# A change to a kernel

A Trainium2 kernel in raw Bass. Each change is traced through the code before it is run; then its result is given, and at the end why.

## The inputs

From the reference program:

~~~python
kernel_name = 'mk_gnn_resnorm_d4_gnn_r16_14e615'
~~~

The reference program's inputs, by name, type and shape:

~~~text
x: float32 [3125, 128]
src: int32 [53125]
dst: int32 [53125]
edge_attr_64: float32 [53125, 64]
edge_type_4: int32 [53125]
edge_weight: float32 [53125]
node_type_3: int32 [3125]
L0_gnn_W_R: float32 [4, 256, 128]
L0_gnn_b_R: float32 [4, 128]
L0_gnn_W_Q: float32 [4, 128, 128]
L0_gnn_b_Q: float32 [4, 128]
L0_gnn_W_K: float32 [4, 128, 128]
L0_gnn_b_K: float32 [4, 128]
L0_gnn_W_V: float32 [4, 128, 128]
L0_gnn_b_V: float32 [4, 128]
L0_gnn_a_w: float32 [256, 1]
L0_gnn_a_b: float32 [1]
L1_gnn_W1: float32 [320, 128]
L1_gnn_b1: float32 [128]
L1_gnn_W2: float32 [128, 128]
L1_gnn_b2: float32 [128]
L1_gnn_Wn: float32 [128, 128]
L1_gnn_bn: float32 [128]
L1_gnn_gamma: float32 [128]
L1_gnn_beta: float32 [128]
L2_gnn_global_context: float32 [64]
L2_gnn_Wk: float32 [3, 128, 128]
L2_gnn_Wq: float32 [3, 128, 128]
L2_gnn_Wv: float32 [3, 128, 128]
L2_gnn_rel_att: float32 [8, 16, 16]
L2_gnn_rel_msg: float32 [8, 16, 16]
L2_gnn_rel_pri: float32 [8]
L2_gnn_Wa: float32 [3, 128, 128]
L2_gnn_skip: float32 [3]
L2_gnn_ln_g: float32 [128]
L2_gnn_ln_b: float32 [128]
L2_gnn_film_w: float32 [64, 256]
L2_gnn_film_b: float32 [256]
~~~

## The kernel

This version passes the check below. Parts that the changes do not touch are left out, as marked.

~~~python
from contextlib import ExitStack
import concourse.bass as bass
from concourse import mybir
from concourse.alu_op_type import AluOpType as ALU
ACT = mybir.ActivationFunctionType
AX = mybir.AxisListType
F32 = mybir.dt.float32
I32 = mybir.dt.int32
P = 128
N = 3125
D = 128
E = 53125
J = 4
GE = J * P
Q = -(-E // GE)
T = Q * J
R = 4
H, DH = 8, 16
NT = 3
# ... lines 20 to 25 left out
EPS = 1e-5
# ... lines 27 to 31 left out
KN = 5
GN = KN * P
NG = -(-N // GN)
# ... lines 35 to 37 left out
NODES = NG * GN
REACH = 64
# ... lines 40 to 46 left out
def build(nc, x, src, dst, edge_attr_64, edge_type_4, edge_weight, node_type_3,
# ... lines 48 to 61 left out
    msg_table = dram("msg_src_table", [NG * GN, D])
    msg_window = dram("msg_dst_table", [NODES + 4 * P, D])
# ... lines 64 to 72 left out
    def sb(name, shape, dt=F32):
        return top.enter_context(nc.sbuf_tensor(name, shape, dt))
    ident = sb("ident", [P, P])
# ... lines 76 to 82 left out
    through = sb("through", [H, Q + 2])
# ... lines 84 to 89 left out
    x_sb = sb("x_sb", [P, NG, KN, D])
# ... lines 91 to 94 left out
    def lay_out(src_t, w_t, near_t, part_t):
        with ExitStack() as ctx:
            def tmp(name, shape, dt=F32):
                return ctx.enter_context(nc.sbuf_tensor(name, shape, dt))
            def sem(name):
                return ctx.enter_context(nc.semaphore(name))
# ... lines 101 to 115 left out
            zeros_set, edges_in, pads_in, made, shifted, based, numbers, keyed, linked, near, turned, copied, stored = (sem(n) for n in
                ("zeros_set", "edges_in", "pads_in", "made", "shifted", "based", "numbers", "keyed", "linked", "near", "turned", "copied", "stored"))
            beside, tops_turned, joined, reached = (sem(n) for n in ("beside", "tops_turned", "joined", "reached"))
# ... lines 119 to 125 left out
            with nc.Block() as block:
# ... lines 127 to 190 left out
                def _(dve):
# ... lines 192 to 206 left out
                    dve.tensor_tensor(tiles(dl_s), tiles(dst_s), tiles(dst_s)[:, :, 0:1].to_broadcast([Q, J, P]),
                                      ALU.subtract).then_inc(keyed, 1)
# ... lines 209 to 217 left out
                    dve.tensor_scalar(shift[:, 1:2], near_s[:, GE - 1:GE], LAST, -1.0, ALU.subtract, ALU.mult).then_inc(near, 1)
# ... lines 219 to 241 left out
                    dve.tensor_scalar(pen[:, :], same[:, :], 1.0, BIG, ALU.subtract, ALU.mult).then_inc(linked, 1)
                    dve.wait_ge(tops_turned, 1)
                    dve.tensor_copy(rows[:, :, :], ps_row).then_inc(joined, 1)
                    dve.memset(cont[:, :], 0.0).then_inc(joined, 1)
                    dve.memset(through[:, :], 0.0).then_inc(joined, 1)
                    dve.tensor_reduce(reach[:, :], ps_top, AX.X, ALU.max).then_inc(reached, 1)
                    dve.wait_ge(joined, 3)
                    dve.tensor_tensor(cont[:, 1:Q], rows[:, 0, 1:Q], rows[:, 1, 0:Q - 1], ALU.is_equal).then_inc(joined, 1)
                    dve.tensor_tensor(through[:, 1:Q + 1], rows[:, 0, :], rows[:, 1, :], ALU.is_equal).then_inc(joined, 1)
                    dve.wait_ge(reached, 1)
                    for g in range(NG - 1):
                        dve.tensor_scalar(late[:, g:g + 1], rows[0:1, 0, READY[g] + 1:READY[g] + 2], float(GN * (g + 1)), float(GE), ALU.is_lt, ALU.mult).then_inc(reached, 1)
                        dve.tensor_scalar(late[:, NG + g:NG + g + 1], rows[0:1, 0, SAFE[g]:SAFE[g] + 1], float(GN * (g + 1) - REACH), float(GE), ALU.is_gt, ALU.mult).then_inc(reached, 1)
                    dve.tensor_copy(late[:, NG - 1:NG], reach[:, 1:2]).then_inc(reached, 1)
                    dve.wait_ge(reached, 2 * NG)
                    dve.tensor_reduce(spread[:, :], late[:, :], AX.X, ALU.max).then_inc(reached, 1)
                    dve.tensor_copy(wide[:, 0:2], reach[:, :]).then_inc(reached, 1)
                    dve.wait_ge(reached, 2 * NG + 1)
                    dve.tensor_copy(wide[:, 3:4], spread[:, :]).then_inc(reached, 1)
                    dve.scalar_tensor_tensor(out=wide[:, 2:3], in0=reach[:, 0:1], scalar=float(REACH // NEAR), in1=reach[:, 1:2],
                                             op0=ALU.mult, op1=ALU.max).then_inc(reached, 1)
                    dve.scalar_tensor_tensor(out=wide[:, 5:6], in0=reach[:, 0:1], scalar=float(REACH // NEAR), in1=spread[:, :],
                                             op0=ALU.mult, op1=ALU.max).then_inc(reached, 1)
# ... lines 265 to 275 left out
                def _(pe):
# ... lines 277 to 296 left out
                    pe.transpose(ps_top[:, 1, :], far_s[:, :], ident[0:Q, 0:Q]).then_inc(tops_turned, 1)
# ... lines 298 to 306 left out
    def scope(ctx, tag, slots=2):
        taken = []
        def sem(name):
            taken.append(nc.alloc_semaphore(f"{tag}_{name}"))
            return taken[-1]
# ... lines 312 to 315 left out
        return (lambda name, shape, dt=F32: ctx.enter_context(nc.sbuf_tensor(f"{tag}_{name}", shape, dt)),
                lambda name, shape: ctx.enter_context(nc.psum_tensor(f"{tag}_{name}", shape, F32)),
                sem,
                lambda name, n=slots: [sem(f"{name}{s}") for s in range(n)])
# ... lines 320 to 357 left out
    def hold(eng, semaphore, count):
        if not (isinstance(count, int) and count <= 0):
            eng.wait_ge(semaphore, count)
    def node_rows(table, g):
        return table[g * GN:(g + 1) * GN, :].rearrange("(a k) f -> a (k f)", k=KN)
    def of_nodes(sums, g, k, step=1, r=0):
        first = (g * GN + k) * step + r
        return sums[:, first:first + (P - 1) * KN * step + 1:KN * step]
    def clear_pads(sp, tables, zeros, stored):
        for table in tables:
            for a in range(NODES, table.shape[0], P):
                sp.dma_start(table[a:a + P, :], zeros[:, :]).then_inc(stored, 16)
    def rel_tables(u_cols, agg, share, parts, by_edge):
        with ExitStack() as ctx:
            tmp, psum, sem, pair = scope(ctx, "t0")
# ... lines 373 to 384 left out
            xg, xt = tmp("xg", [P, 2, KN, D]), tmp("xt", [P, 2, KN, D])
# ... lines 386 to 389 left out
            tables_in, scores_in, turned, xt_ready, up_mm, low_mm, up_out, low_out, dots, u_mm, filled, cleared, zeroed, pads_st = (
                sem(n) for n in ("tables_in", "scores_in", "turned", "xt_ready", "up_mm", "low_mm", "up_out", "low_out", "dots",
                                 "u_mm", "filled", "cleared", "zeroed", "pads_st"))
            x_in, up_st, low_st = pair("x_in"), pair("up_st"), pair("low_st")
            with nc.Block() as block:
                @block.sync
                def _(sp):
                    def load(g):
                        hold(sp, turned, g - 1)
                        sp.dma_start(xg[:, g % 2, :, :].rearrange("p k f -> p (k f)"), node_rows(x_pad, g)).then_inc(x_in[g % 2], 16)
# ... lines 400 to 430 left out
                def _(pool):
# ... lines 432 to 438 left out
                    pool.memset(agg[:, :], 0.0).then_inc(cleared, 1)
                    pool.memset(share[:, :], 0.0).then_inc(cleared, 1)
                    pool.memset(parts[:, :, :], 0.0).then_inc(cleared, 1)
                @block.tensor
                def _(pe):
                    pe.wait_ge(tables_in, 16 * 3)
                    def turn(g):
                        pe.wait_ge(x_in[g % 2], 16 * (g // 2 + 1))
# ... lines 447 to 450 left out
                    def project(g):
                        pe.wait_ge(xt_ready, g + 1)
                        for k in range(KN):
                            at = KN * g + k
                            hold(pe, up_out, at - 1)
                            pe.matmul(ps_up[at % 2][:, :], xt[:, g % 2, k, :], w_up[:, :, :].rearrange("f r g -> f (r g)"), start=True, stop=True).then_inc(up_mm, 1)
                            hold(pe, low_out, at - 1)
                            pe.matmul(ps_low[at % 2][:, :], xt[:, g % 2, k, :], w_low[:, :, :].rearrange("f r g -> f (r g)"), start=True, stop=True).then_inc(low_mm, 1)
# ... lines 459 to 467 left out
                def _(act):
                    def copy_x(g):
                        act.wait_ge(turned, g + 1)
                        hold(act, low_mm, KN * (g - 1))
                        act.copy(xt[:, g % 2, :, :], ps_x[:, 0:KN, :]).then_inc(xt_ready, 1)
                    copy_x(0)
                    for g in range(NG):
# ... lines 475 to 477 left out
                        for k in range(KN):
                            at = KN * g + k
                            act.wait_ge(up_mm, at + 1)
                            act.copy(up[:, g % 2, k, :, 0:D], ps_up[at % 2][:, :].rearrange("p (r f) -> p r f", f=D)).then_inc(up_out, 1)
                @block.vector
                def _(dve):
# ... lines 484 to 490 left out
                    dve.tensor_reduce(of_type[:, :], ident[0:CROWS, 0:CROWS].rearrange("p (r i) -> p r i", i=CH), AX.X, ALU.add).then_inc(dots, 1)
# ... lines 492 to 511 left out
    def stats_of(dve, rows, stats, mean_var, var_eps, stat, aggr, eps, count):
# ... lines 513 to 516 left out
        for k in range(KN):
            st = dve.bn_aggr(mean_var[:, k, :], stats[:, k, :])
        st.then_inc(aggr, 1)
        dve.wait_ge(aggr, count)
        dve.tensor_scalar(var_eps[:, :], mean_var[:, :, 1], EPS, None, ALU.add).then_inc(eps, 1)
    def rel_layer(u_cols, agg, share, parts):
        with ExitStack() as ctx:
            tmp, psum, sem, pair = scope(ctx, "e0")
            GS, SLOTS, WS, KS, SS, AHEAD = 6, CH + 8, 3, 2, 2, CH + 8
            gathered = tmp("gathered", [P, GS, J, 2 * D])
# ... lines 527 to 540 left out
            ps_r = [psum(f"ps_r{s}", [P, J, D]) for s in range(3)]
            ps_a = [psum(f"ps_a{s}", [P, 512]) for s in range(2)]
# ... lines 543 to 547 left out
            wv, bv, w_tab = tmp("wv", [P, R, D]), tmp("bv", [J * R, D]), tmp("w_tab", [P, 2 * D])
            h_joint = tmp("h_joint", [Q, D])
            h, y, rows = tmp("h", [P, KN, D]), tmp("y", [P, KN, D]), tmp("rows", [P, 2, KN, D])
            flat_h, flat_y = h[:, :, :].rearrange("p k f -> p (k f)"), y[:, :, :].rearrange("p k f -> p (k f)")
            stats, mean_var = tmp("stats", [P, KN, 6]), tmp("mean_var", [P, KN, 2])
            var_eps, root, inverse = (tmp(n, [P, KN]) for n in ("var_eps", "root", "inverse"))
            at_node = rows[0:Q, 0, :, :].rearrange("q k f -> q (k f)")
            xt = h
# ... lines 556 to 560 left out
            ps_n = psum("ps_n", [P, 2, 512])
            flat_n = ps_n[:, :, :].rearrange("p b f -> p (b f)")
            tiles_n = flat_n[:, 0:KN * D].rearrange("p (k f) -> p k f", f=D)
            SHARE = J * TCOLS * R
            src_in, keys_in, win_in = pair("src_in", GS), pair("keys_in", KS), pair("win_in", WS)
            links_in, cleared, set_up = sem("links_in"), sem("cleared"), sem("set_up")
            ends_laid, ends_mm, ends_out, linked, step, j_exped, weights_mm, at_nodes, joint_mm, joint_out = (sem(n) for n in
                ("ends_laid", "ends_mm", "ends_out", "linked", "step", "j_exped", "weights_mm", "at_nodes", "joint_mm", "joint_out"))
            weights_in, h_mm, negated, elu_exped, elu, with_x, stat, aggr, eps, rooted, flipped, normed = (sem(n) for n in
                ("weights_in", "h_mm", "negated", "elu_exped", "elu", "with_x", "stat", "aggr", "eps", "rooted", "flipped", "normed"))
            x_in = [sem(f"x_in{g}") for g in range(NG)]
            turned, xt_ready, tab_mm, rows_out, stored = (sem(n) for n in ("turned", "xt_ready", "tab_mm", "rows_out", "stored"))
            JOIN, PARTS, N_WEIGHTS = 15, 13, 3 + J
            pairs = [(0, 2), (2, 4), (4, KN)]
            flat = lambda a: a.rearrange("r q n -> r (q n)")
            spread_made, expanded, joined, shaped, scaled, reduced = (sem(n) for n in
                ("spread_made", "expanded", "joined", "shaped", "scaled", "reduced"))
            repeated, rows_turned, leaned, soft, exped, back_turned, attn_ready = (sem(n) for n in
                ("repeated", "rows_turned", "leaned", "soft", "exped", "back_turned", "attn_ready"))
            bounded, inverted = sem("bounded"), sem("inverted")
# ... lines 581 to 586 stand in the diff
                steps, at = {}, -1
                for g in range(NG):
                    at = max(at + 1, CH * ((reached(g, early) - 1) // CH + 1) + 10)
# ... lines 590 to 598 stand in the diff
                    hold(pool, reduced, q - GS + 1)
                    hold(pool, expanded, q)
                    pool.nop(nofuse=True)
                    for j in range(J):
                        pool.indirect_dma_start(gathered[:, q % GS, j, :], None, rel_table,
                                                bass.IndirectOffsetOnAxis(ap=rel_idx[:, q * J + j:q * J + j + 1], axis=0)).then_inc(src_in[q % GS], 16)
            def sync_program(sp, nw, early):
# ... lines 606 to 620 left out
                def store(g):
                    sp.wait_ge(rows_out, 3 * (g + 1))
                    sp.dma_start(node_rows(msg_table, g), rows[:, 0, :, :].rearrange("p k f -> p (k f)")).then_inc(stored, 16)
                    sp.dma_start(node_rows(msg_window, g), rows[:, 1, :, :].rearrange("p k f -> p (k f)")).then_inc(stored, 16)
                links(0)
                late = {}
                for t, g, part in turns(early):
                    if part == PARTS - 1:
# ... lines 629 to 635 left out
                    if t == 2:
                        sp.dma_start(wv[:, :, :], L0_gnn_W_V.rearrange("r f g -> f r g")).then_inc(weights_in, 16)
                        for j in range(J):
                            sp.dma_start(bv[j * R:(j + 1) * R, :], L0_gnn_b_V).then_inc(weights_in, 16)
                        sp.dma_start(w_tab[:, 0:D], L1_gnn_W1[0:D, :]).then_inc(weights_in, 16)
                        sp.dma_start(w_tab[:, D:2 * D], L1_gnn_W1[D:2 * D, :]).then_inc(weights_in, 16)
                    if 4 <= t < 4 + NG:
# ... lines 643 to 648 stand in the diff
                    for w in range(nw):
                        at = nw * q + w
                        pe.wait_ge(win_in[at % WS], 16 * J * (at // WS + 1))
                        pe.wait_ge(spread_made, at + 1)
                        if w == 0:
                            hold(pe, joined, q - 2)
                        for j in range(J):
                            mm = pe.matmul(ps_r[q % 3][:, j, :], spread[:, at % SS, j * P:(j + 1) * P], window[:, at % WS, j, :],
                                           start=(w == 0 and (nw == 1 or j == 0)), stop=(w == nw - 1), skip_group_check=True)
                        mm.then_inc(expanded, 1)
                def total_up(p):
                    c, i = divmod(p, CH)
                    for w in range(nw):
                        at = nw * p + w
                        pe.wait_ge(marked, at + 1)
                        hold(pe, added, J * (at - 1))
                        hold(pe, shared, J * (at - 1))
                        hold(pe, parted, (at - 2) // nw + 1)
                        by_key = typed[:, at % 2, :, :, :].rearrange("p j n r -> p (j n r)")
                        for j in reversed(range(J)):
                            a, b = (j + 1) * TCOLS * R - P if j else 0, (j + 1) * TCOLS * R
                            pe.matmul(ps_a[at % 2][:, a:b], rel[:, p % SLOTS, j, :], by_key[:, a:b], start=True, stop=True, skip_group_check=True)
                        pe.matmul(ps_a[at % 2][0:J * R, SHARE:SHARE + J * TCOLS], attn[:, c % 2, i, :, :].rearrange("p j r -> p (j r)"),
                                  onehot[:, at % 2, :, :].rearrange("p j n -> p (j n)"), start=True, stop=True, skip_group_check=True).then_inc(summed, 1)
                def turn_rows(c):
# ... lines 674 to 677 left out
                    for j in range(J):
                        mm = pe.transpose(ps_s[:, j, :], a_rep[:, j, :, :].rearrange("p r i -> p (r i)"), ident[:, :])
                    mm.then_inc(rows_turned, 1)
                def columns(c):
                    pe.wait_ge(soft, SOFT * (c + 1))
                    hold(pe, attn_ready, c)
                    for to, frm in ((ps_b, ex), (ps_d, total)):
                        for j in range(J):
                            mm = pe.transpose(to[:, j, :], frm[:, j * P:(j + 1) * P], ident[0:CROWS, 0:CROWS])
# ... lines 687 to 693 left out
                def spread_weights(g):
                    W = reached(g, early)
                    pe.wait_ge(step, JOIN * g + 12)
                    hold(pe, rows_out, 3 * g)
                    for n in range(2):
                        for r in range(R):
                            mm = pe.matmul(ps_n[:, n, r * W:(r + 1) * W], ident[0:R, r:r + 1].to_broadcast([R, P]), most[:, 0:W, n],
                                           start=True, stop=True, skip_group_check=True)
                    mm.then_inc(weights_mm, 1)
                def joint(g):
                    W = reached(g, early)
                    pe.wait_ge(weights_in, 16 * N_WEIGHTS)
                    pe.wait_ge(step, JOIN * (g + 1))
                    for r in range(R):
                        pe.matmul(ps_n[0:W, 0, 0:D], flat_h[:, r * W:(r + 1) * W], wv[:, r, :], start=(r == 0), stop=False)
                    for n in range(2):
                        mm = pe.matmul(ps_n[0:W, 0, 0:D], most[:, 0:W, n], bv[0:R, :], start=False, stop=(n == 1))
                    mm.then_inc(joint_mm, 1)
                def sums(g, a):
                    W = reached(g, early)
                    pe.wait_ge(added, J * nw * W)
                    pe.wait_ge(shared, J * nw * W)
                    pe.wait_ge(at_nodes, g + 1)
                    pe.wait_ge(joint_out, g + 1)
                    for k in range(a, min(a + 2, KN)):
                        for r in range(R):
                            pe.matmul(tiles_n[:, k, :], of_nodes(agg, g, k, R, r), wv[:, r, :], start=(r == 0), stop=False, skip_group_check=True)
                        pe.matmul(tiles_n[:, k, :], of_nodes(share, g, k), bv[:, :], start=False, stop=False, skip_group_check=True)
                        mm = pe.matmul(tiles_n[:, k, :], at_node[0:W, k:k + (P - 1) * KN + 1:KN], h_joint[0:W, :], start=False, stop=True, skip_group_check=True)
                    mm.then_inc(h_mm, 1)
                def turn(g):
                    pe.wait_ge(normed, g + 1)
                    for k in range(KN):
                        mm = pe.transpose(tiles_n[:, k, :], x_sb[:, g, k, :], ident[:, :])
                    mm.then_inc(turned, 1)
                def tables(g, n):
                    pe.wait_ge(xt_ready, g + 1)
                    if n == 2:
                        pe.wait_ge(rows_out, 3 * g + 1)
                    a, b = pairs[n]
# ... lines 734 to 739 stand in the diff
                        expand(t)
                    if late == 0 and 1 <= c <= NCH:
                        turn_rows(c - 1)
                    if late == 3 and 1 <= c <= NCH:
                        columns(c - 1)
                    if 0 <= t - AHEAD < Q:
# ... lines 746 to 752 left out
                    if part in (5, 6, 7):
                        sums(g, 2 * (part - 5))
                    if part == 10:
                        turn(g)
                    if part == 11:
                        tables(g, 0)
# ... lines 759 to 764 stand in the diff
                    act.wait_ge(keys_in[q % KS], 16 * (q // KS + 1))
                    hold(act, spread_made, at)
                    hold(act, expanded, at - SS + 1)
                    act.activation(spread[:, at % SS, :], keys[:, q % KS, :], ACT.Abs, bias=key_lane[0:NEAR_KEYS, w:w + 1]).then_inc(parted_keys, 1)
                    act.wait_ge(parted_keys, at + 1)
                    act.activation(spread[:, at % SS, :], spread[:, at % SS, :], ACT.Relu, bias=1.0, scale=-1.0).then_inc(spread_made, 1)
                def mark_nodes(p, w):
# ... lines 772 to 774 left out
                    for j in range(J):
                        far = act.activation(distance[:, j, 0:n], marked_by, ACT.Abs, bias=tile_part_t[:, p * J + j:p * J + j + 1], scale=-1.0)
# ... lines 777 to 779 left out
                    act.activation(onehot[:, at % 2, :, 0:n], distance[:, :, 0:n], ACT.Relu, bias=1.0, scale=-1.0).then_inc(node_marked, 1)
                def reduce(q):
# ... lines 782 to 784 left out
                    for j in range(J):
                        rd = act.activation(gathered[:, q % GS, j, D:2 * D], gathered[:, q % GS, j, D:2 * D], ACT.Copy, accum_out=a_now[:, c % 2, j, i:i + 1])
# ... lines 787 to 791 left out
                def exponents(c):
                    act.wait_ge(soft, SOFT * c + 8)
                    act.activation(ex[:, :], ex[:, :], ACT.Exp, scale=-1.0).then_inc(exped, 1)
                def join_exponents(g):
                    W2 = 2 * reached(g, early)
                    act.wait_ge(step, JOIN * g + 6)
                    act.activation(j_run[:, 0:W2], j_run[:, 0:W2], ACT.Exp).then_inc(j_exped, 1)
                def take_joint(g):
                    W = reached(g, early)
                    act.wait_ge(joint_mm, g + 1)
                    hold(act, h_mm, 3 * g)
                    act.copy(h_joint[0:W, :], ps_n[0:W, 0, 0:D]).then_inc(joint_out, 1)
                def elu_part(g):
                    act.wait_ge(h_mm, 3 * (g + 1))
                    act.activation(h[:, :, :], tiles_n, ACT.Relu, scale=-1.0).then_inc(negated, 1)
                    act.wait_ge(negated, g + 1)
                    act.activation(h[:, :, :], h[:, :, :], ACT.Exp, scale=-1.0).then_inc(elu_exped, 1)
                def node_root(g):
                    act.wait_ge(eps, g + 1)
                    hold(act, flipped, g)
                    act.activation(root[:, :], var_eps[:, :], ACT.Sqrt).then_inc(rooted, 1)
                def copy_x(g):
                    act.wait_ge(turned, g + 1)
                    act.wait_ge(elu, g + 1)
                    act.copy(xt[:, :, :], tiles_n).then_inc(xt_ready, 1)
                def table_rows(g, n):
                    a, b = pairs[n]
                    if n == 0:
                        hold(act, stored, 32 * g)
# ... lines 821 to 826 stand in the diff
                    act.wait_ge(cleared, 1)
                for t, g, part in turns(early):
                    c, late = divmod(t - 3, CH)
                    p = t - AHEAD
                    if nw > 1 and t < Q:
                        for w in range(nw):
                            spread_out(t, w)
# ... lines 834 to 851 left out
                        elu_part(g)
                    if part == 8:
                        node_root(g)
                    if part == 10:
                        copy_x(g)
                    if part == 11:
                        table_rows(g, 0)
# ... lines 859 to 864 stand in the diff
                    dve.wait_ge(src_in[q % GS], 16 * J * (q // GS + 1))
                    hold(dve, summed, nw * (q - SLOTS + 1))
                    dve.tensor_tensor(rel[:, q % SLOTS, :, :], gathered[:, q % GS, :, 0:D], ps_r[q % 3][:, :, :], ALU.add).then_inc(joined, 1)
                def lean(q):
                    dve.wait_ge(joined, q + 1)
                    dve.scalar_tensor_tensor(out=rel[:, q % SLOTS, :, :], in0=rel[:, q % SLOTS, :, :], scalar=0.2, in1=rel[:, q % SLOTS, :, :],
                                             op0=ALU.mult, op1=ALU.max).then_inc(shaped, 1)
                def scale(q):
                    dve.wait_ge(shaped, q + 1)
                    dve.tensor_tensor(gathered[:, q % GS, :, D:2 * D], rel[:, q % SLOTS, :, :], gathered[:, q % GS, :, D:2 * D], ALU.mult).then_inc(scaled, 1)
# ... lines 875 to 882 left out
                def add(p, w, bases):
# ... lines 884 to 886 left out
                    for j in range(J):
                        to = bass.ds(bases[j] * R + w * NEAR_KEYS, NEAR_KEYS)
                        hold(dve, added, J * at + j)
                        dve.tensor_tensor(agg[:, to], agg[:, to], ps_a[at % 2][:, j * TCOLS * R:j * TCOLS * R + NEAR_KEYS], ALU.add).then_inc(added, 1)
                        to = bass.ds(bases[j] + w * NEAR, NEAR)
                        hold(dve, shared, J * at + j)
                        dve.scalar_tensor_tensor(out=share[:, to], in0=ps_a[at % 2][0:J * R, SHARE + j * TCOLS:SHARE + j * TCOLS + NEAR],
                                                 scalar=of_tile[:, j:j + 1], in1=share[:, to], op0=ALU.mult, op1=ALU.add).then_inc(shared, 1)
                    if w == 0:
                        strays = ps_a[at % 2][:, 0:SHARE].rearrange("p (j n r) -> p n r j", n=TCOLS, r=R)[:, NEAR:TCOLS, :, :]
                        dve.tensor_reduce(parts[:, 2 * p + 1:2 * p + 3, :], strays, AX.X, ALU.add).then_inc(parted, 1)
                def repeat(c):
# ... lines 899 to 905 left out
                    dve.tensor_scalar(mine[:, :], mine[:, :], 1.0, NEG, ALU.subtract, ALU.mult).then_inc(soft, 1)
# ... lines 907 to 913 left out
                def maxima(c):
# ... lines 915 to 922 left out
                    dve.scalar_tensor_tensor(out=ex[:, :], in0=total[:, :], scalar=-1e20, in1=ex[:, :], op0=ALU.max, op1=ALU.subtract).then_inc(soft, 1)
# ... lines 924 to 934 left out
                def shares(c):
# ... lines 936 to 938 left out
                    dve.reciprocal(sums_of[:, :, :], sums_of[:, :, :]).then_inc(inverted, 1)
# ... lines 940 to 950 left out
                def set_links():
# ... lines 952 to 960 left out
                    dve.tensor_scalar(gate[:, :], link[:, :], 1.0, BIG, ALU.subtract, ALU.mult).then_inc(linked, 1)
# ... lines 962 to 965 left out
                    dve.tensor_scalar(flat(absent[:, :, :]), flat(there[:, :, :]), 1.0, NEG, ALU.subtract, ALU.mult).then_inc(linked, 1)
                    dve.wait_ge(linked, 12)
                def join_maxima(g):
# ... lines 969 to 985 left out
                    dve.tensor_tensor(j_run[:, 0:W2], flat(most[:, 0:W, :]), j_total[:, 0:W2], ALU.subtract).then_inc(step, 1)
                def join_shares(g):
                    at = JOIN * g
                    W = reached(g, early)
# ... lines 990 to 999 left out
                    dve.reciprocal(j_run[:, 0:W2], j_total[:, 0:W2]).then_inc(step, 1)
                    dve.wait_ge(step, at + 11)
                    dve.tensor_tensor(most[:, 0:W, :], count[:, 0:W, :], j_run[:, 0:W2].rearrange("h (q n) -> h q n", n=2), ALU.mult).then_inc(step, 1)
                def join_scale(g):
                    at = JOIN * g
                    W = reached(g, early)
                    by_part = parts[:, 0:2 * W, :].rearrange("p (q n) r -> p n r q", n=2)
                    dve.wait_ge(weights_mm, g + 1)
                    dve.wait_ge(parted, W)
                    hold(dve, tab_mm, 3 * g)
                    hold(dve, normed, g)
                    dve.tensor_tensor(flat_y[:, 0:R * W].rearrange("p (r q) -> p r q", q=W), ps_n[:, 0, 0:R * W].rearrange("p (r q) -> p r q", q=W),
                                      by_part[:, 0, :, :], ALU.mult).then_inc(step, 1)
                    dve.tensor_tensor(flat_h[:, 0:R * W].rearrange("p (r q) -> p r q", q=W), ps_n[:, 1, 0:R * W].rearrange("p (r q) -> p r q", q=W),
# ... lines 1014 to 1016 left out
                    hold(dve, stored, 32 * g)
                    for n in range(2):
                        a = n * (GN // 2)
                        hot = dve.tensor_scalar(at_node[:, a:a + GN // 2], iota[0:Q, 0:GN // 2], float(g * GN + a), first_s[:, 0:1], ALU.add, ALU.is_equal)
                    hot.then_inc(at_nodes, 1)
                def add_up(g):
                    dve.wait_ge(elu_exped, g + 1)
                    dve.scalar_tensor_tensor(out=y[:, :, :], in0=tiles_n, scalar=0.0, in1=h[:, :, :], op0=ALU.max, op1=ALU.add).then_inc(elu, 1)
                    dve.wait_ge(elu, g + 1)
                    dve.wait_ge(x_in[g], 16)
                    dve.scalar_tensor_tensor(out=y[:, :, :], in0=y[:, :, :], scalar=-1.0, in1=x_sb[:, g, :, :], op0=ALU.add, op1=ALU.add).then_inc(with_x, 1)
                    dve.wait_ge(with_x, g + 1)
                    stats_of(dve, y[:, :, :], stats[:, :, :], mean_var[:, :, :], var_eps[:, :], stat, aggr, eps, g + 1)
                def norm(g):
                    dve.wait_ge(rooted, g + 1)
                    dve.reciprocal(inverse[:, :], root[:, :]).then_inc(flipped, 1)
                    dve.wait_ge(flipped, g + 1)
                    for k in range(KN):
                        st = dve.tensor_scalar(x_sb[:, g, k, :], y[:, k, :], mean_var[:, k, 0:1], inverse[:, k:k + 1], ALU.subtract, ALU.mult)
                    st.then_inc(normed, 1)
                def add_all(p):
                    bases = window_bases([dve.engine], p)
                    for w in range(nw):
# ... lines 1040 to 1045 stand in the diff
                dve.tensor_reduce(of_type[:, :], by_type, AX.X, ALU.add).then_inc(set_up, 1)
                dve.tensor_reduce(place_of[:, :], by_type.rearrange("p r i -> p i r"), AX.X, ALU.add).then_inc(set_up, 1)
                dve.wait_ge(set_up, 2)
                set_links()
                if nw > 1:
                    dve.memset(onehot[:, :, :, :], 0.0).then_inc(cleared, 1)
                    dve.wait_ge(cleared, 1)
                for t, g, part in turns(early):
# ... lines 1054 to 1063 left out
                    if 0 <= t - 1 < Q:
                        lean(t - 1)
                        scale(t - 1)
# ... lines 1067 to 1080 left out
                    if part == 0:
                        join_maxima(g)
                    if part == 1:
                        join_shares(g)
                    if part == 3:
                        join_scale(g)
                    if part == 8:
# ... lines 1088 to 1093 stand in the diff
                    pool_program(pool)
                @block.sync
                def _(sp):
                    tiles_and_spread(sp, lambda nw, early: sync_program(sp, nw, early))
                @block.tensor
                def _(pe):
                    tiles_and_spread(pe, lambda nw, early: pe_program(pe, nw, early))
# ... lines 1101 to 1106 left out
    def messages(agg1, below, bucket):
        with ExitStack() as ctx:
            tmp, psum, sem, pair = scope(ctx, "e1")
            GS, WS, HS = 6, 4, 6
# ... lines 1111 to 1115 left out
            gathered = tmp("gathered", [P, GS, J, D])
# ... lines 1117 to 1121 left out
            ps_t, ps_m, ps_a = psum("ps_t", [P, J, P]), psum("ps_m", [P, J, D]), psum("ps_a", [P, REACH])
            ps_h = [psum(f"ps_h{s}", [P, J, D]) for s in range(2)]
            weights_in, win_in, attr_in, src_in = sem("weights_in"), pair("win_in", WS), pair("attr_in", HS), pair("src_in", GS)
            cleared, tail_in, marked, turned, copied, sides_mm, h_mm, h_out, m_mm, biased, m_out, a_mm, added = (sem(n) for n in
                ("cleared", "tail_in", "marked", "turned", "copied", "sides_mm", "h_mm", "h_out", "m_mm", "biased", "m_out", "a_mm", "added"))
# ... lines 1127 to 1129 left out
            wk, wv, wkt = tmp("wk", [P, NT, D]), tmp("wv", [P, NT, D]), tmp("wkt", [P, 2, NT, D])
# ... lines 1131 to 1135 left out
            masked, xt = tmp("masked", [P, 2, KN, NT, D]), tmp("xt", [P, 2, NT, D])
            rows, q_rows = tmp("rows", [P, 2, KN, 2 * D]), tmp("q_rows", [P, 2, KN, D])
            stats, mean_var = tmp("stats", [P, 2, KN, 6]), tmp("mean_var", [P, 2, KN, 2])
            var_eps, root, inverse = (tmp(n, [P, 2, KN]) for n in ("var_eps", "root", "inverse"))
            stats2, mean_var2 = tmp("stats2", [P, 2, KN, 6]), tmp("mean_var2", [P, 2, KN, 2])
            var_eps2, root2, inverse2 = (tmp(n, [P, 2, KN]) for n in ("var_eps2", "root2", "inverse2"))
            ps_n, ps_x, ps_r = psum("ps_n", [P, K4, D]), psum("ps_x", [P, K4, D]), psum("ps_r", [P, 512])
            node_weights_in, ready, w_mm, w_out, masks, n_mm, n_out, summed, stat, aggr, eps, rooted, flipped, normed, scaled, again = (sem(n) for n in
                ("node_weights_in", "ready", "w_mm", "w_out", "masks", "n_mm", "n_out", "summed", "stat", "aggr", "eps", "rooted", "flipped", "normed",
                 "scaled", "again"))
            stat2, aggr2, eps2, rooted2, flipped2, normed2, masked_made = (sem(n) for n in
                ("stat2", "aggr2", "eps2", "rooted2", "flipped2", "normed2", "masked_made"))
            x_turned, xt_ready, tab_mm, kv_out, q_out, pads_st = (sem(n) for n in ("x_turned", "xt_ready", "tab_mm", "kv_out", "q_out", "pads_st"))
            stored = pair("stored")
            below_made, shifted_down, by_edge_in = sem("below_made"), sem("shifted_down"), sem("by_edge_in")
            N_WEIGHTS = 9 + 2 * H
# ... lines 1152 to 1168 left out
            def sync_program(sp, nw, early):
                def load(q):
# ... lines 1171 to 1181 left out
                    for w in range(nw):
                        at = nw * q + w
                        hold(sp, sides_mm, at - WS + 1)
                        sp.dma_start(lhs[0:REACH, at % WS, :], msg_window[bass.ds(base + w * REACH, REACH), :]).then_inc(win_in[at % WS], 16)
                def store(g):
                    s = g % 2
                    sp.wait_ge(kv_out, KN * (g + 1))
                    sp.dma_start(node_rows(kv_table, g), rows[:, s, :, :].rearrange("p k f -> p (k f)")).then_inc(stored[s], 16)
                    sp.wait_ge(q_out, KN * (g + 1))
                    sp.dma_start(node_rows(q_window, g), q_rows[:, s, :, :].rearrange("p k f -> p (k f)")).then_inc(stored[s], 16)
# ... lines 1192 to 1200 left out
                for t, g, part in turns(early):
# ... lines 1202 to 1207 left out
                    if t == 2:
# ... lines 1209 to 1212 left out
                        sp.dma_start(wv[:, :, :], L2_gnn_Wv.rearrange("t f c -> f t c")).then_inc(node_weights_in, 16)
# ... lines 1214 to 1223 left out
                sp.wait_ge(stored[0], 32 * (-(-NG // 2)))
                sp.wait_ge(stored[1], 32 * (NG // 2))
            def pe_program(pe, nw, early):
# ... lines 1227 to 1242 left out
                def first_layer(q, w):
# ... lines 1244 to 1247 left out
                    pe.matmul(ps_h[q % 2][:, :, :], lhs[0:k, at % WS, :], rhs[0:k, at % 2, :], start=(w == 0), stop=False, skip_group_check=True).then_inc(sides_mm, 1)
# ... lines 1249 to 1267 left out
                def weights():
# ... lines 1269 to 1276 left out
                    for t in range(NT):
                        hold(pe, w_out, 2 + t)
                        pe.matmul(ps_r[:, 0:D], wkt[:, 0, t, :], att[:, :, :].rearrange("c h o -> c (h o)"), start=True, stop=True)
                        pe.matmul(ps_r[:, D:2 * D], wkt[:, 1, t, :], msg[:, :, :].rearrange("c h o -> c (h o)"), start=True, stop=True).then_inc(w_mm, 1)
                def update(g, half):
                    pe.wait_ge(added, nw * (min(READY[g], Q - 1) + 1))
# ... lines 1283 to 1327 left out
            def act_program(act, nw, early):
                def copy(q, w):
                    at = nw * q + w
                    k = P if w == 0 else REACH
                    act.wait_ge(turned, at + 1)
                    hold(act, sides_mm, at - 1)
                    act.copy(rhs[0:k, at % 2, :], ps_t[0:k, :, :].rearrange("k j e -> k (j e)")).then_inc(copied, 1)
                def hide(q):
                    act.wait_ge(h_mm, q + 1)
                    hold(act, m_mm, q - 1)
                    act.activation(hidden[:, q % 2, :, :], ps_h[q % 2][:, :, :], ACT.Relu, bias=b1[:, 0:1]).then_inc(h_out, 1)
                def send(q):
                    act.wait_ge(biased, q + 1)
                    hold(act, a_mm, nw * (q - 1))
                    act.activation(message[:, q % 2, :, :], shifted[:, q % 2, :, :], ACT.Relu).then_inc(m_out, 1)
                def weights():
                    for n in range(2):
                        act.wait_ge(w_mm, n + 1)
                        act.copy(wkt[:, n, :, :], ps_x[:, 0:NT, :]).then_inc(w_out, 1)
                    act.wait_ge(node_weights_in, 16 * N_WEIGHTS)
                    for t in range(NT):
                        act.wait_ge(w_mm, 3 + t)
                        act.copy(w_all[:, t, 0:2 * D], ps_r[:, 0:2 * D]).then_inc(w_out, 1)
                def first_root(g):
                    act.wait_ge(eps, g + 1)
                    hold(act, flipped, g - 1)
                    act.activation(root[:, g % 2, :], var_eps[:, g % 2, :], ACT.Sqrt).then_inc(rooted, 1)
                def second_root(g):
                    act.wait_ge(eps2, g + 1)
                    hold(act, flipped2, g - 1)
                    act.activation(root2[:, g % 2, :], var_eps2[:, g % 2, :], ACT.Sqrt).then_inc(rooted2, 1)
                def copy_x(at):
                    act.wait_ge(x_turned, at + 1)
                    hold(act, tab_mm, at - 1)
                    act.copy(xt[:, at % 2, :, :], ps_x[:, 0:NT, :]).then_inc(xt_ready, 1)
                def table_rows(at):
# ... lines 1364 to 1367 left out
                    act.copy(rows[:, g % 2, k, :], ps_r[:, 0:2 * D]).then_inc(kv_out, 1)
                    act.copy(q_rows[:, g % 2, k, :], ps_r[:, 2 * D:C]).then_inc(q_out, 1)
# ... lines 1370 to 1394 left out
            def dve_program(dve, nw, early):
# ... lines 1396 to 1406 left out
                def add(q):
                    base = group_base_of(dve.engine, q)
                    for w in range(nw):
# ... lines 1410 to 1413 left out
                        dve.tensor_tensor(agg1[:, to], agg1[:, to], ps_a[:, :], ALU.add).then_inc(added, 1)
# ... lines 1415 to 1426 left out
                def update(g, half):
# ... lines 1428 to 1430 left out
                    dve.tensor_tensor(r1[:, s, a:b, :], ps_n[:, 0:b - a, :], bn[:, :].unsqueeze(1).to_broadcast([P, b - a, D]), ALU.add).then_inc(n_out, 1)
# ... lines 1432 to 1437 left out
                def norm(g):
                    s = g % 2
                    dve.tensor_tensor(v[:, s, :, :], x_sb[:, g, :, :], wide_b(beta), ALU.add).then_inc(scaled, 1)
                    dve.wait_ge(rooted, g + 1)
                    dve.reciprocal(inverse[:, s, :], root[:, s, :]).then_inc(flipped, 1)
# ... lines 1443 to 1445 left out
                    st.then_inc(normed, 1)
                    dve.wait_ge(normed, g + 1)
# ... lines 1448 to 1452 left out
                def norm_again(g):
                    s = g % 2
                    dve.wait_ge(rooted2, g + 1)
                    dve.reciprocal(inverse2[:, s, :], root2[:, s, :]).then_inc(flipped2, 1)
# ... lines 1457 to 1523 left out
    def head_and_rows(agg2, parts, below, bucket, first_bucket, bucket_base):
        with ExitStack() as ctx:
            tmp, psum, sem, pair = scope(ctx, "e2")
            ROWS = CH * H
            RING, WS = 24, 3
            SIZES = [CH] * NCH
            PARTS = len(SIZES)
# ... lines 1531 to 1551 left out
            share = most[:, :, :].rearrange("h q n -> h n q")
# ... lines 1553 to 1560 left out
            stats, mean_var = tmp("stats", [P, KN, 6]), tmp("mean_var", [P, KN, 2])
            var_eps, root, inverse = (tmp(n, [P, KN]) for n in ("var_eps", "root", "inverse"))
# ... lines 1563 to 1577 left out
            at_node = y[0:Q, :, :].rearrange("q k f -> q (k f)")
# ... lines 1579 to 1584 left out
            ps_a = [psum(f"ps_a{s}", [P, 512]) for s in range(2)]
# ... lines 1586 to 1589 left out
            ps_n = [psum(f"ps_n{s}", [P, 512]) for s in range(2)]
# ... lines 1591 to 1597 left out
            distant, spread_made, expanded, taken, reduced, weighed, marked, marked_far, summed, parted, added = (sem(n) for n in
# ... lines 1599 to 1602 left out
            linked, step, j_exped, at_nodes, parts_turned, joint_mm, joined = (sem(n) for n in
# ... lines 1604 to 1608 left out
            SOFT, JOIN, N_WEIGHTS, SET_UP = 9, 16, 8, 4
# ... lines 1610 to 1618 left out
            def turns(early):
# ... lines 1620 to 1625 left out
                end = max(at, first_row(early) + Q + 1)
# ... lines 1627 to 1723 left out
            def pe_program(pe, nw, gw, early):
# ... lines 1725 to 1750 left out
                def total_up(p):
                    pe.wait_ge(weighed, p + 1)
                    for w in range(nw):
# ... lines 1754 to 1762 left out
                        for j in range(J):
                            to = ps_a[at % 2]
                            if nw == 1:
                                wide_hot, n = onehot[:, p % 2, :, :].rearrange("p j n -> p (j n)"), P if j < J - 1 else gw + 2
                                mm = pe.matmul(to[:, 0:n], weighted[:, p % 2, j, :], wide_hot[:, j * (gw + 2):j * (gw + 2) + n], start=(j == 0), stop=(j == J - 1),
                                               skip_group_check=True)
# ... lines 1769 to 2274 left out
    def last_nodes(first_bucket, bucket_base):
        with ExitStack() as ctx:
            tmp, psum, sem, pair = scope(ctx, "n3")
            RS, HS, AS, SIDE, FORE = 6, 8, 4, 2 * BUCKET, 4
# ... lines 2279 to 2284 left out
            stats, mean_var = tmp("stats", [P, 2, KN, 6]), tmp("mean_var", [P, 2, KN, 2])
            var_eps, root, inverse = (tmp(n, [P, 2, KN]) for n in ("var_eps", "root", "inverse"))
            ps_a = [psum(f"ps_a{s}", [P, SIDE]) for s in range(AS)]
            ps_n = [psum(f"ps_n{s}", [P, 8, D]) for s in range(2)]
            rows_in = pair("rows_in", RS)
            cleared, moved, shifted, marked, distant, marked_a, summed, added, n_mm, own_made, mixed, stat, aggr, eps, rooted, flipped, normed = (sem(n) for n in
                ("cleared", "moved", "shifted", "marked", "distant", "marked_a", "summed", "added", "n_mm", "own_made", "mixed", "stat", "aggr", "eps", "rooted",
                 "flipped", "normed"))
            stored = pair("stored")
# ... lines 2294 to 2460 left out
    with ExitStack() as layer0:
        agg = layer0.enter_context(nc.sbuf_tensor("agg0", [P, (N + 1 + P) * R], F32))
        share = layer0.enter_context(nc.sbuf_tensor("share", [J * R, N + 1 + P], F32))
# ... lines 2464 to 2498 left out
~~~

## The check

Each version is built for the chip and then run in the instruction-level simulator with its race detector on. The run must end, and the outputs must be finite and agree with the reference within bounds. A version can fail by a data race, a semaphore race, a deadlock, NaN or inf, wrong values, a read of memory that it has not written, or a refusal by the build. The simulator fills memory that was never written with NaN and refuses most reads of bytes that still belong to an earlier tile.

## Change 1, to the kernel above

~~~diff
--- before.py
+++ after.py
@@ -581,6 +581,11 @@
             node_marked, marked, distant, parted_keys, summed, added, shared, parted, tiles_told = (sem(n) for n in
                 ("node_marked", "marked", "distant", "parted_keys", "summed", "added", "shared", "parted", "tiles_told"))
             SOFT = 12
+            last_mm, last_negated, last_exped, last_step, last_eps, last_rooted, last_flipped, last_normed, last_turned, last_xt, last_tab, last_rows = (
+                sem(n) for n in ("last_mm", "last_negated", "last_exped", "last_step", "last_eps", "last_rooted", "last_flipped", "last_normed",
+                                 "last_turned", "last_xt", "last_tab", "last_rows"))
+            rows_last = gathered[:, 0:2, :, :].rearrange("p s j f -> p (s j f)")[:, 0:2 * KN * D].rearrange("p (h k f) -> p h k f", h=2, f=D)
+            last_tile = [ps_n[:, 0, 0:D], ps_n[:, 1, 0:D], ps_r[0][:, 0, :], ps_r[1][:, 0, :], ps_r[2][:, 0, :]]
             def reached(g, early):
                 return READY[g] + 1 if early else Q
             def turns(early):
@@ -590,9 +595,10 @@
                     for part in range(3):
                         steps[at + part] = (g, part)
                     at = max(at + 3, reached(g, early) + AHEAD + 1)
-                    for part in range(3, PARTS):
+                    end = PARTS if g < NG - 1 else 5
+                    for part in range(3, end):
                         steps[at + part - 3] = (g, part)
-                    at += PARTS - 4
+                    at += end - 4
                 return [(t, *steps.get(t, (None, None))) for t in range(max(at + 1, Q + AHEAD + 2))]
             def pool_program(pool):
                 for q in range(Q):
@@ -643,6 +649,9 @@
                         sp.dma_start(x_sb[:, t - 4, :, :].rearrange("p k f -> p (k f)"), node_rows(x_pad, t - 4)).then_inc(x_in[t - 4], 16)
                 for t in sorted(late):
                     store(late[t])
+                sp.wait_ge(last_rows, KN)
+                for n, table in enumerate((msg_table, msg_window)):
+                    sp.dma_start(node_rows(table, NG - 1), rows_last[:, n, :, :].rearrange("p k f -> p (k f)")).then_inc(stored, 16)
                 sp.wait_ge(stored, 32 * NG)
             def pe_program(pe, nw, early):
                 def expand(q):
@@ -734,6 +743,28 @@
                     for k in range(a, b):
                         mm = pe.matmul(ps_n[:, n % 2, (k - a) * 2 * D:(k - a + 1) * 2 * D], xt[:, k, :], w_tab[:, :], start=True, stop=True)
                     mm.then_inc(tab_mm, 1)
+                def last_sums(g, k):
+                    W = reached(g, early)
+                    if k == 0:
+                        pe.wait_ge(added, J * nw * W)
+                        pe.wait_ge(shared, J * nw * W)
+                        pe.wait_ge(at_nodes, g + 1)
+                        pe.wait_ge(joint_out, g + 1)
+                        pe.wait_ge(joined, Q)
+                        pe.wait_ge(parted, Q)
+                    for r in range(R):
+                        pe.matmul(last_tile[k], of_nodes(agg, g, k, R, r), wv[:, r, :], start=(r == 0), stop=False, skip_group_check=True)
+                    pe.matmul(last_tile[k], of_nodes(share, g, k), bv[:, :], start=False, stop=False, skip_group_check=True)
+                    pe.matmul(last_tile[k], at_node[0:W, k:k + (P - 1) * KN + 1:KN], h_joint[0:W, :], start=False, stop=True,
+                              skip_group_check=True).then_inc(last_mm, 1)
+                def last_turn(g, k):
+                    pe.wait_ge(last_normed, k + 1)
+                    hold(pe, last_xt, k - 1)
+                    pe.transpose(ps_a[k % 2][:, 0:D], x_sb[:, g, k, :], ident[:, :]).then_inc(last_turned, 1)
+                def last_table(k):
+                    pe.wait_ge(last_xt, k + 1)
+                    hold(pe, last_rows, k - 1)
+                    pe.matmul(ps_n[:, k % 2, 0:2 * D], xt[:, k, :], w_tab[:, :], start=True, stop=True).then_inc(last_tab, 1)
                 for t, g, part in turns(early):
                     c, late = divmod(t - 3, CH)
                     if t < Q:
@@ -759,6 +790,13 @@
                         tables(g, 1)
                     if part == 12:
                         tables(g, 2)
+                for k in range(KN):
+                    last_sums(NG - 1, k)
+                for k in range(KN + 1):
+                    if k < KN:
+                        last_turn(NG - 1, k)
+                    if k:
+                        last_table(k - 1)
             def act_program(act, nw, early):
                 def spread_out(q, w):
                     at = nw * q + w
@@ -821,6 +859,20 @@
                     act.wait_ge(tab_mm, 3 * g + n + 1)
                     act.copy(rows[:, :, a:b, :].rearrange("p h k f -> p k h f"),
                              ps_n[:, n % 2, 0:(b - a) * 2 * D].rearrange("p (k h f) -> p k h f", h=2, f=D)).then_inc(rows_out, 1)
+                def last_elu(k):
+                    act.wait_ge(last_mm, k + 1)
+                    act.activation(h[:, k, :], last_tile[k], ACT.Relu, scale=-1.0).then_inc(last_negated, 1)
+                    act.wait_ge(last_negated, k + 1)
+                    act.activation(h[:, k, :], h[:, k, :], ACT.Exp, scale=-1.0).then_inc(last_exped, 1)
+                def last_root(a, b):
+                    act.wait_ge(last_eps, b)
+                    act.activation(root[:, a:b], var_eps[:, a:b], ACT.Sqrt).then_inc(last_rooted, 1)
+                def last_copy(k):
+                    act.wait_ge(last_turned, k + 1)
+                    act.copy(xt[:, k, :], ps_a[k % 2][:, 0:D]).then_inc(last_xt, 1)
+                def last_row(k):
+                    act.wait_ge(last_tab, k + 1)
+                    act.copy(rows_last[:, :, k, :], ps_n[:, k % 2, 0:2 * D].rearrange("p (h f) -> p h f", f=D)).then_inc(last_rows, 1)
                 if nw == 1:
                     spread_out(0, 0)
                 else:
@@ -859,6 +911,15 @@
                         table_rows(g, 1)
                     if part == 12:
                         table_rows(g, 2)
+                for k in range(KN):
+                    last_elu(k)
+                last_root(0, KN - 1)
+                last_root(KN - 1, KN)
+                for k in range(KN + 1):
+                    if k < KN:
+                        last_copy(k)
+                    if k:
+                        last_row(k - 1)
             def dve_program(dve, nw, early):
                 def join(q):
                     dve.wait_ge(expanded, nw * (q + 1))
@@ -1040,6 +1101,27 @@
                         if nw > 1:
                             mark(p, w)
                         add(p, w, bases)
+                def last_sum(g, k):
+                    at = 4 * k
+                    dve.wait_ge(last_exped, k + 1)
+                    if k == 0:
+                        dve.wait_ge(x_in[g], 16)
+                        hold(dve, normed, g)
+                    dve.scalar_tensor_tensor(out=y[:, k, :], in0=last_tile[k], scalar=0.0, in1=h[:, k, :], op0=ALU.max, op1=ALU.add).then_inc(last_step, 1)
+                    dve.wait_ge(last_step, at + 1)
+                    dve.scalar_tensor_tensor(out=y[:, k, :], in0=y[:, k, :], scalar=-1.0, in1=x_sb[:, g, k, :], op0=ALU.add, op1=ALU.add).then_inc(last_step, 1)
+                    dve.wait_ge(last_step, at + 2)
+                    dve.bn_stats(stats[:, k, :], y[:, k, :]).then_inc(last_step, 1)
+                    dve.wait_ge(last_step, at + 3)
+                    dve.bn_aggr(mean_var[:, k, :], stats[:, k, :]).then_inc(last_step, 1)
+                    dve.wait_ge(last_step, at + 4)
+                    dve.tensor_scalar(var_eps[:, k:k + 1], mean_var[:, k, 1:2], EPS, None, ALU.add).then_inc(last_eps, 1)
+                def last_norm(g, n, a, b):
+                    dve.wait_ge(last_rooted, n + 1)
+                    dve.reciprocal(inverse[:, a:b], root[:, a:b]).then_inc(last_flipped, 1)
+                    dve.wait_ge(last_flipped, n + 1)
+                    for k in range(a, b):
+                        dve.tensor_scalar(x_sb[:, g, k, :], y[:, k, :], mean_var[:, k, 0:1], inverse[:, k:k + 1], ALU.subtract, ALU.mult).then_inc(last_normed, 1)
                 dve.tensor_reduce(of_tile[:, :], ident[0:J * R, 0:J * R].rearrange("p (j r) -> p j r", r=R), AX.X, ALU.add).then_inc(tiles_told, 1)
                 dve.wait_ge(tiles_told, 1)
                 by_type = ident[0:CROWS, 0:CROWS].rearrange("p (r i) -> p r i", i=CH)
@@ -1088,6 +1170,10 @@
                         add_up(g)
                     if part == 9:
                         norm(g)
+                for k in range(KN):
+                    last_sum(NG - 1, k)
+                last_norm(NG - 1, 0, 0, KN - 1)
+                last_norm(NG - 1, 1, KN - 1, KN)
             with nc.Block() as block:
                 @block.gpsimd
                 def _(pool):
~~~

### Trace

1. Hunks in order.
- Names: 12 semaphores; `rows_last`, a view of `gathered` slots 0 and 1; `last_tile`, five [P, D] PSUM views in ps_n bank 0, ps_n bank 1, and ps_r[0], [1], [2].
- `turns`: the last group stops after part 4.
- Sync: two stores of group NG-1 from `rows_last` after `last_rows`.
- PE: `last_sums`, `last_turn` (into ps_a), `last_table` (into ps_n), then the tail loops.
- ACT: `last_elu`, `last_root`, `last_copy`, `last_row`, then the tail.
- DVE: `last_sum`, `last_norm`, then the tail.

2. Sizes. GN = 640, NG = 5, so the last g is 4; Q = 104. `gathered` slots 0:2 hold 2*4*256 = 2048 floats per partition. The slice takes 2*5*128 = 1280, which splits as h=2, k=5, f=128. There is no new tensor, so SBUF and PSUM do not grow. The scope's printed semaphores come to about 70, plus 12, against the 256 the Trainium skill's overview gives per core, of which some are reserved.

3. Schedule. For g = 4 `at` is at least Q+AHEAD+1, parts 3 and 4 sit at `at` and `at+1`, and `at += 1` makes range(at+1) include both. Are later parts needed for g = 4? Parts 5 to 12 carry `sums`, elu, root, norm, `turn`, `tables` and the store. `join_scale` is part 3 on DVE and contains the `at_nodes` increment. The dispatch lines of `joint` and `take_joint` are left out; `joint` waits for step JOIN*(g+1) and must precede `sums` at part 5 on PE. ACT's exact part for `take_joint` is unseen. No printed line places it at or after 5.

4. Counts elsewhere. For g = 4 `take_joint` holds h_mm at 12, `join_scale` holds tab_mm at 12 and normed at 4, and `spread_weights` holds rows_out at 12. Groups 0 to 3 supply all of these. `stored` reaches 128 from them, and the two new DMAs add 32, giving 160 = 32*NG. Could a new store help satisfy the DVE's wait for 128? The new DMAs follow last_rows >= 5, which follows last_mm, which follows at_nodes >= 5, which follows that wait. The increment is ordered after the wait.

5. `last_sums`, k = 0 writes ps_n bank 0. Its previous content is the joint result, read by `take_joint`, and `joint_out >= 5` orders that read. Bank 1 held the spread weights read in `join_scale`; `joint` waited for the steps. k = 2, 3, 4 write ps_r[0..2], whose last reader is `join`; `joined >= Q` covers all 104. Each k starts with `start=(r == 0)`, which clears its own bank's bits, and no other group is open there. `agg` and `share` are covered by added and shared; `h_joint` and `at_node` by joint_out and at_nodes; `wv` and `bv` by the wait in `joint`.

6. Bank sharing during the sums. The PE goes from tile 0 to tile 4 with no holds, but all five banks differ. ACT reads tile k after last_mm >= k+1, and DVE reads it after last_exped >= k+1, once ACT's read has completed (`last_negated` sits between). With k = 0 at the DVE, ACT may be in tile 1 and PE in tile 2: three banks.

7. `h`. Does `last_elu(0)` overwrite flat_h while `joint` reads it? `joint_mm` leads to `joint_out` and then to last_mm, so that read is over. `xt = h`: `last_copy(0)` writes h[:, 0] after last_turned >= 1, which needs last_normed >= 1. DVE increments that after every `last_sum`, whose reads of h were each confirmed through `last_step`.

8. DVE counts. `last_step` gains four per k. k = 0 waits 1, 2, 3, 4; k = 2 starts at 8 and waits 9 to 12; k = 4 waits 17 to 20. Every y, stats and mean_var read after write is guarded. The vector page warns that the drain gives no same-engine visibility, and these waits supply it. Old readers of y, mean_var and inverse are `norm(3)`, covered by normed >= 4. x_sb group 4 is covered by x_in[4].

9. Roots. `last_root(0, 4)` waits last_eps 4 while DVE may write var_eps column 4: disjoint. `last_root(4, 5)` waits 5. Root's former reader, `reciprocal` of g = 3, was awaited through flipped before DVE advanced. `last_norm` waits last_rooted 1, then 2, and last_flipped 1, then 2. last_normed climbs to 4, then 5, matching `last_turn`'s k+1. x_sb is overwritten only after its read by step 2 of that k.

10. ps_a for the transposes. Its last readers are the DVE adds and the stray reduction. added, shared and parted are awaited, and last_normed follows the whole DVE loop anyway. Turn 0 uses bank 0, turn 1 bank 1; turn 2 holds last_xt >= 1, that is copy 0 done; turn 4 holds >= 3. No transpose shares a bank with a live copy.

11. `last_table`. Table 0 uses ps_n bank 0, last read by `last_sum(0)`, finished. Table 2 holds last_rows >= 1, so row 0 was read; table 4 holds >= 3. The output is 256 floats, inside one bank. `last_row` copies [P, 2, 128] to [P, 2, 128].

12. Can the tail lock? PE: turn0, turn1, table0, turn2, table1, turn3, table2, turn4, table3, table4. ACT: copy0, copy1, row0, copy2, row1, copy3, row2, copy4, row3, row4. Turn 2 needs copy0, table 2 needs row0 and turn 4 needs copy2: each is earlier in ACT's order than anything it blocks. DVE depends on ACT's roots only, which precede the copies.

13. `rows_last` over `gathered`. The final users of slots 0 and 1 are q = 102 and 103: the Pool DMA (seen by `join` through src_in), `join`'s read (joined >= Q), and `scale`'s write and ACT's `reduce`, which lie before the scores that feed attn, summed and added. ACT's write comes after last_tab, downstream of all that. All five k are written before last_rows reaches 5, so the DMAs read no stale bytes. `rows` stays intact as at_node.

14. Both spread variants run the same tail in their own branch; nw enters only through J*nw*W.

15. Weighing: no fault is found. The riskiest access is the reuse of ps_r and `gathered`; `pe.wait_ge(joined, Q)` and the chain through `added` close it. The residual doubt is the unseen dispatch part of `take_joint`. The forecast is a pass.

Verdict before the run: it passes the check (chance of passing: 88 in 100).

### Result

The version passed the check. It also gave the right result on a Trainium2 chip.

## Why change 1 passed

A near version failed with a data race:

~~~text
PsumBankConflict: PSUM bank conflict (core 0): Activation READ(e0_ps_n) and the earlier PE WRITE(e0_ps_n) both use PSUM bank 6, partitions 0-31, and nothing orders them: the earlier instruction is PE instruction #1391 and engine Activation is only synchronized with PE instructions through #1382.
Prior Instruction I-34017 :  PE Matmult out=[dt.float32@e0_ps_n_set+256:[[1024, 128], [1, 128]]] in=[dt.float32@e0_wv_set+256:[[512, 128], [1, 128]], dt.float32@agg0_set+10250:[[13016, 128], [20, 128]]] start_tensor_calc=False stop_tensor_calc=False tile_size=(128, 128) tile_position=(0, 0) 
[cut]
~~~

From that version to this one (the hunks that bear on the fault; one other is left out):

~~~diff
--- before.py
+++ after.py
@@ -586,4 +586,5 @@
                                  "last_turned", "last_xt", "last_tab", "last_rows"))
             rows_last = gathered[:, 0:2, :, :].rearrange("p s j f -> p (s j f)")[:, 0:2 * KN * D].rearrange("p (h k f) -> p h k f", h=2, f=D)
+            last_tile = [ps_n[:, 0, 0:D], ps_n[:, 1, 0:D], ps_r[0][:, 0, :], ps_r[1][:, 0, :], ps_r[2][:, 0, :]]
             def reached(g, early):
                 return READY[g] + 1 if early else Q
@@ -750,19 +751,19 @@
                         pe.wait_ge(at_nodes, g + 1)
                         pe.wait_ge(joint_out, g + 1)
+                        pe.wait_ge(joined, Q)
+                        pe.wait_ge(parted, Q)
                     for r in range(R):
-                        pe.matmul(tiles_n[:, k, :], of_nodes(agg, g, k, R, r), wv[:, r, :], start=(r == 0), stop=False, skip_group_check=True)
-                    pe.matmul(tiles_n[:, k, :], of_nodes(share, g, k), bv[:, :], start=False, stop=False, skip_group_check=True)
-                    pe.matmul(tiles_n[:, k, :], at_node[0:W, k:k + (P - 1) * KN + 1:KN], h_joint[0:W, :], start=False, stop=True,
+                        pe.matmul(last_tile[k], of_nodes(agg, g, k, R, r), wv[:, r, :], start=(r == 0), stop=False, skip_group_check=True)
+                    pe.matmul(last_tile[k], of_nodes(share, g, k), bv[:, :], start=False, stop=False, skip_group_check=True)
+                    pe.matmul(last_tile[k], at_node[0:W, k:k + (P - 1) * KN + 1:KN], h_joint[0:W, :], start=False, stop=True,
                               skip_group_check=True).then_inc(last_mm, 1)
                 def last_turn(g, k):
                     pe.wait_ge(last_normed, k + 1)
-                    if k == 0:
-                        pe.wait_ge(joined, Q)
-                    hold(pe, last_xt, k - J + 1)
-                    pe.transpose(ps_r[0][:, k % J, :], x_sb[:, g, k, :], ident[:, :]).then_inc(last_turned, 1)
+                    hold(pe, last_xt, k - 1)
+                    pe.transpose(ps_a[k % 2][:, 0:D], x_sb[:, g, k, :], ident[:, :]).then_inc(last_turned, 1)
                 def last_table(k):
                     pe.wait_ge(last_xt, k + 1)
                     hold(pe, last_rows, k - 1)
-                    pe.matmul(ps_r[1 + k % 2][:, 0:2, :].rearrange("p h f -> p (h f)"), xt[:, k, :], w_tab[:, :], start=True, stop=True).then_inc(last_tab, 1)
+                    pe.matmul(ps_n[:, k % 2, 0:2 * D], xt[:, k, :], w_tab[:, :], start=True, stop=True).then_inc(last_tab, 1)
                 for t, g, part in turns(early):
                     c, late = divmod(t - 3, CH)
@@ -861,5 +862,5 @@
                 def last_elu(k):
                     act.wait_ge(last_mm, k + 1)
-                    act.activation(h[:, k, :], tiles_n[:, k, :], ACT.Relu, scale=-1.0).then_inc(last_negated, 1)
+                    act.activation(h[:, k, :], last_tile[k], ACT.Relu, scale=-1.0).then_inc(last_negated, 1)
                     act.wait_ge(last_negated, k + 1)
                     act.activation(h[:, k, :], h[:, k, :], ACT.Exp, scale=-1.0).then_inc(last_exped, 1)
@@ -1107,5 +1108,5 @@
                         dve.wait_ge(x_in[g], 16)
                         hold(dve, normed, g)
-                    dve.scalar_tensor_tensor(out=y[:, k, :], in0=tiles_n[:, k, :], scalar=0.0, in1=h[:, k, :], op0=ALU.max, op1=ALU.add).then_inc(last_step, 1)
+                    dve.scalar_tensor_tensor(out=y[:, k, :], in0=last_tile[k], scalar=0.0, in1=h[:, k, :], op0=ALU.max, op1=ALU.add).then_inc(last_step, 1)
                     dve.wait_ge(last_step, at + 1)
                     dve.scalar_tensor_tensor(out=y[:, k, :], in0=y[:, k, :], scalar=-1.0, in1=x_sb[:, g, k, :], op0=ALU.add, op1=ALU.add).then_inc(last_step, 1)
~~~

The easiest place to break is PE running ahead in `last_sums` while ACT and DVE read the tile just finished. There is no hold between the five tiles, so only separate banks protect them: `last_tile = [ps_n[:, 0, 0:D], ps_n[:, 1, 0:D], ps_r[0][:, 0, :], ps_r[1][:, 0, :], ps_r[2][:, 0, :]]`.

The near version wrote `tiles_n[:, k, :]`, which puts k = 0 to 3 in one 2 KiB bank. In its message the PE write at ps_n offset 256 is k = 2; agg0 offset 10250 = (4*640 + 2)*4 + 2, so g = 4, r = 2. A tile takes six matmuls, so #1391 being the third of k = 2 makes #1382 the last of k = 0. The ACT read is therefore likely `last_elu(0)` on tile 0, released by `last_mm` = 1. The columns are disjoint but the bank is shared, which both the message and the Trainium skill's PSUM page forbid.

Moving tiles 2 to 4 into ps_r means that `join` must have finished its reads there, which `pe.wait_ge(joined, Q)` ensures, with Q = 104. `pe.wait_ge(parted, Q)` orders the last stray reduction from ps_a. `last_turn` and `last_table` alternate two banks, with holds on `last_xt` and `last_rows`.

The trace in hindsight. The forecast was right. Step 6 decided it: five banks, and no hold on PE needed. Step 5 supplied the entry waits for ps_r and ps_n. The run disproves no step, but one sentence of step 12 is wrong against the code: DVE does not depend on ACT's roots only, since `last_sum` also waits for `last_exped` from `last_elu`. ACT issues every `last_elu` before its roots and copies, so the conclusion that the tail cannot lock stands. Step 8 is incomplete on `y`: it names only `norm(3)`, yet `join_scale(4)` writes `flat_y` later, and the lines that consume it are left out. Step 3 rested on the unseen dispatch of `joint` and `take_joint`; the simulator pass settles for this run that they still execute for g = 4. Step 13 rested partly on unseen lines of `reduce` and the scores. Step 15 ranked the reuse of ps_r and `gathered` highest, while the near failure lay in the banks of step 6.

To carry over. When whole-group PSUM work is split per tile so that another engine can start on tile k, check that the producer's next tiles lie in other banks or wait for the read. Disjoint columns of one bank and a per-tile semaphore are not enough.
